# A change to a kernel

A Trainium2 kernel in raw Bass. Each change is traced through the code before it is run; then its result is given, and at the end why.

## The inputs

From the reference program:

~~~python
kernel_name = 'mk_flamingo_gated_d2_seqx_r8_cc2f31'
~~~

The reference program's inputs, by name, type and shape:

~~~text
x: float32 [4, 256, 256]
ctx_512: float32 [4, 256, 64]
g_xattn: float32 [2]
g_ffn: float32 [2]
L0_xattn_Wq: float32 [64, 64]
L0_xattn_Wk: float32 [64, 64]
L0_xattn_gamma_raw: float32 []
L0_ffn_gate_weight: float32 [8, 256]
L0_ffn_gate_up_weights: float32 [8, 352, 256]
L0_ffn_down_weights: float32 [8, 256, 176]
L0_ffn_shared_gate_up: float32 [704, 256]
L0_ffn_shared_down: float32 [256, 352]
L1_xattn_Wq: float32 [2048, 256]
L1_xattn_w_kc_q: float32 [16, 128, 192]
L1_xattn_w_kc_kv: float32 [16, 128, 64]
L1_xattn_W_qr: float32 [16, 192, 64]
L1_xattn_W_kr: float32 [16, 64, 64]
L1_xattn_Wo: float32 [256, 2048]
L1_ffn_gate_w: float32 [256, 16]
L1_ffn_expert_bias: float32 [16]
L1_ffn_shared_gate_w: float32 [256, 128]
L1_ffn_shared_up_w: float32 [256, 128]
L1_ffn_shared_down_w: float32 [128, 256]
L1_ffn_experts_gate_up: float32 [16, 256, 256]
L1_ffn_experts_down: float32 [16, 128, 256]
~~~

## The kernel

This version passes the check below. Parts that the changes do not touch are left out, as marked.

~~~python
from contextlib import ExitStack
import numpy as np
import concourse.bass as bass
from concourse import mybir
F32 = mybir.dt.float32
F32R = mybir.dt.float32r
U32 = mybir.dt.uint32
I32 = mybir.dt.int32
BF16 = mybir.dt.bfloat16
ALU = mybir.AluOpType
ACT = mybir.ActivationFunctionType
AX_X = mybir.AxisListType.X
P = 128
B, S, D = 4, 256, 256
T = B * S
NT = T // P
KD = D // P
# ... lines 18 to 23 left out
NSH = (FS0 + P - 1) // P
N0 = R0 + NSH
# ... lines 26 to 36 left out
H, KH, CQ, R = 16, 128, 192, 64
NPAIR = H // 2
# ... lines 39 to 42 left out
GOFF = KD * 2 * CQ
# ... lines 44 to 46 left out
def build(nc, a, out):
    with ExitStack() as ctx:
# ... lines 49 to 54 left out
        bank = [ctx.enter_context(nc.psum_tensor(f"bank{i}", [P, 512], F32)) for i in range(8)]
# ... lines 56 to 185 left out
        folds = nc.dram_tensor("folds", (NPAIR, P, FW), F32, kind="Internal").ap()
        class Seq:
            def __init__(self, eng, name):
                self.eng, self.sem, self.n = eng, sem(name), 0
# ... lines 190 to 192 left out
            def wait(self):
                self.eng.wait_ge(self.sem, self.n)
# ... lines 195 to 211 left out
        s_f, s_fcp = sems("folds", "done", "parts_copied")
# ... lines 213 to 235 left out
        class Norm:
            def __init__(self, sems_of, i, hf, banks):
                self.i, self.hf, self.banks = i, hf, banks
                self.var, self.root, self.ln, self.tr, self.h, self.l = sems_of
                self.tiles = slice(4 * hf, 4 * hf + 4)
            def stats(self, seq):
# ... lines 242 to 248 left out
                nc.vector.tensor_scalar(var[:, self.tiles], mv[:, self.tiles, 1], EPS, None,
                                        ALU.add).then_inc(self.var, 1)
            def act_root(self, act):
                act.wait_ge(self.var, self.i + 1)
                nc.scalar.activation(root[:, self.tiles], var[:, self.tiles], ACT.Sqrt).then_inc(self.root, 1)
            def scale(self, dve, seq):
# ... lines 255 to 270 left out
            def pe_transpose(self, pe):
# ... lines 272 to 280 left out
            def act_high(self, act):
                for g in range(2):
                    b, h, _ = self.views(g)
                    act.wait_ge(self.tr, 2 * self.i + g + 1)
                    nc.scalar.activation(h, b, ACT.Copy).then_inc(self.h, 1)
            def low(self, dve):
                for g in range(2):
                    b, h, lo = self.views(g)
                    dve.wait_ge(self.h, 2 * self.i + g + 1)
                    nc.vector.tensor_tensor(lo, b, h, ALU.subtract).then_inc(self.l, 1)
            def pe_whole(self, pe):
                pe.wait_ge(self.l, 2 * self.i + 2)
# ... lines 293 to 295 left out
        n_ffn0 = [Norm(later_norm, hf, hf, ((5, 6), (6, 7))[hf]) for hf in range(2)]
        n_att = [Norm(later_norm, 2 + hf, hf, (6, 7)) for hf in range(2)]
        n_ffn1 = [Norm(later_norm, 4 + hf, hf, (0, 1) if hf == 0 else (6, 7)) for hf in range(2)]
# ... lines 299 to 301 left out
        class Router:
            def __init__(self, layer, hf, norm, tbank, lbank, cbank=None):
                self.layer, self.hf, self.norm, self.tbank, self.lbank, self.cbank = layer, hf, norm, tbank, lbank, cbank
                self.ne = (E0, E1)[layer]
                self.lT, self.lTc, self.logit, self.act, self.shift, self.comb, self.cT, self.cTc, self.row, self.rowc = route_sems[layer]
                self.ts = slice(4 * hf, 4 * hf + 4)
                self.lg = bank[lbank][:, 0:4 * self.ne].rearrange("p (t e) -> p t e", e=self.ne)
            def pe_logits(self, pe):
# ... lines 310 to 317 left out
            def act_logits(self, act):
                act.wait_ge(self.lT, self.hf + 1)
                nc.scalar.activation(lgT[0:self.ne, :], bank[self.tbank][0:self.ne, :],
                                     ACT.Copy).then_inc(self.lTc, 1)
            def pe_turn_logits(self, pe):
                pe.wait_ge(self.lTc, self.hf + 1)
                ne = self.ne
                for t in range(4):
                    last = nc.tensor.matmul(bank[self.lbank][:, t * ne:(t + 1) * ne], lgT[0:ne, t * P:(t + 1) * P],
                                            ident[0:ne, 0:ne], start=True, stop=True, is_transpose=True)
                last.then_inc(self.logit, 1)
# ... lines 329 to 346 left out
        def route0_shift(r, dve, seq):
            ts = r.ts
            dve.wait_ge(r.logit, r.hf + 1)
            seq.link(nc.vector.tensor_reduce(rmax[:, ts], r.lg, AX_X, ALU.max))
            nc.vector.tensor_tensor(sel[:, ts, 0:E0], r.lg, wide(rmax[:, ts], E0), ALU.subtract).then_inc(r.shift, 1)
        def route0_choose(r, dve, seq):
# ... lines 353 to 363 left out
        def comb_pe(r, pe):
            pe.wait_ge(r.comb, r.hf + 1)
            for j in range(4):
                last = nc.tensor.matmul(bank[r.cbank][0:E0, j * P:(j + 1) * P], comb[:, 4 * r.hf + j, 0:E0], ident[:],
                                        start=True, stop=True, is_transpose=True)
            last.then_inc(r.cT, 1)
# ... lines 370 to 383 left out
        def choose1(r, dve, seq):
# ... lines 385 to 401 left out
            nc.vector.tensor_tensor(chosen[:, ts, :], ohs[:, ts, 0, :], ohs[:, ts, 1, :],
                                    ALU.add).then_inc(s_chosen, 1)
# ... lines 404 to 491 left out
        def rows_of(dve, seq):
# ... lines 493 to 497 left out
            nc.vector.tensor_tensor(rows_u[:], rows_f[:], past[:], ALU.add).then_inc(s_row_of, 1)
# ... lines 499 to 508 left out
        route = [[Router(0, 0, n_ffn0[0], 5, 6, 7), Router(0, 1, n_ffn0[1], 7, 6, 7)],
                 [Router(1, 0, n_ffn1[0], 1, 2), Router(1, 1, n_ffn1[1], 7, 6)]]
        class Ffn:
            def __init__(self, layer, n, loops):
# ... lines 513 to 521 left out
            def run(self, eng, body, hooks):
                for c in range(2 * self.n - 1):
                    first, count = self.loops[c // self.n]
                    at = c % self.n - first
# ... lines 526 to 534 left out
            def load_gateup(self, sp, st):
                sp.dma_start(raw[st.b][:, 0:GU], self.weights[st.e][:, 0:GU]).then_inc(self.raw_g[st.b], 16)
            def load_down(self, sp, st):
                sp.dma_start(raw[st.b][:, GU:WC], self.weights[st.e][:, GU:WC]).then_inc(self.raw_d[st.b], 16)
# ... lines 539 to 552 left out
            def split_gateup(self, act, st):
                act.wait_ge(self.raw_g[st.b], st.loads * 16)
                nc.scalar.activation(wt_h[st.b][:, 0:GU], raw[st.b][:, 0:GU], ACT.Copy).then_inc(self.wgh, 1)
            def split_down(self, act, st):
                act.wait_ge(self.raw_d[st.b], st.loads * 16)
# ... lines 558 to 561 left out
            def act_high(self, act, st):
                act.wait_ge(self.hid, st.k + 1)
                nc.scalar.activation(hid_h[st.b][:], hid[st.b][:], ACT.Copy).then_inc(self.hh, 1)
# ... lines 565 to 580 left out
            def low(self, eng, vec, st):
                eng.wait_ge(self.hh, st.k + 1)
                vec.tensor_tensor(hid_l[st.b][:], hid[st.b][:], hid_h[st.b][:],
                                        ALU.subtract).then_inc(self.hl, 1)
            def add(self, dve, st):
                dve.wait_ge(self.down, st.k + 1)
                for t in range(4):
                    last = nc.vector.scalar_tensor_tensor(
                        out=x[:, 4 * st.hf + t, :], in0=bank[4 + t // 2][:, (t % 2) * D:(t % 2 + 1) * D],
                        scalar=tg[:, 3:4], in1=x[:, 4 * st.hf + t, :], op0=ALU.mult, op1=ALU.add)
                last.then_inc(self.acc, 1)
# ... lines 592 to 598 left out
            def gateup(self, pe, st):
                for wp, xps in ((wt_h, (xT_h, xT_l)), (wt_l, (xT_h,))):
                    pe.wait_ge(self.wgh if wp is wt_h else self.wgl, st.k + 1)
# ... lines 602 to 616 left out
            def pe_down(self, pe, st):
# ... lines 618 to 620 left out
                for hp, wps in ((hid_h, (wt_h, wt_l)), (hid_l, (wt_h,))):
                    pe.wait_ge(self.hh if hp is hid_h else self.hl, st.k + 1)
# ... lines 623 to 630 left out
            def prog_sp(self, sp, hooks):
# ... lines 632 to 636 left out
                def body(st):
                    if st.loop or st.k + 4 < 2 * self.n:
                        sp.wait_ge(self.wgl, st.k + 3)
                        self.load_gateup(sp, st.plus(4))
                    if st.loop or st.k + 3 < 2 * self.n:
                        sp.wait_ge(self.wdl, st.k + 2)
                        self.load_down(sp, st.plus(3))
                self.run(sp, body, hooks)
            def prog_pool(self, pool, hooks):
                def body(st):
                    if st.loop or st.k + 2 < 2 * self.n:
                        self.low_gateup(pool, st.plus(2))
                    self.low_down(pool, st.plus(1))
                    if self.low_on_pool(st):
                        self.low(pool, nc.gpsimd, st.plus(1))
                self.run(pool, body, hooks)
            def first_lows(self, pool):
                self.low_gateup(pool, Step(self.n, 0))
                self.low_down(pool, Step(self.n, 0))
                self.low_gateup(pool, Step(self.n, 1))
            def prog_act(self, act, hooks, mid):
                def body(st):
                    nx = st.plus(1)
                    if st.loop or st.k + 2 < 2 * self.n:
                        self.split_gateup(act, st.plus(2))
                    self.act_silu(act, nx)
                    if st.loop or st.k:
                        act.wait_ge(self.down, st.k)
                    self.split_down(act, nx)
                    if not st.loop and st.k in mid:
                        mid[st.k]()
                    self.act_high(act, nx)
                self.run(act, body, hooks)
            def first_splits(self, act):
# ... lines 671 to 687 stand in the diff
                    self.hidden(dve, nx)
                    beside(st, 1)
                    if not self.low_on_pool(st):
                        if self.layer == 0 and st.c == N0 - 1:
# ... lines 692 to 697 stand in the diff
                self.n, self.c, self.ii = n, c, ii
                self.loop = ii is not None
                self.hf, self.b = c // n, c % 2
                if self.loop:
                    self.k, self.e, self.loads = ii * 2 + c, ii * 2 + c % n, ii + (c // 2 + 1)
                else:
                    self.k, self.e, self.loads = c, c % n, c // 2 + 1
            def plus(self, d):
                return Step(self.n, self.c + d, self.ii)
        class Blocks:
# ... lines 708 to 720 left out
            def prog_pool(self, pool):
                self.place(pool, 0)
                self.place(pool, 1)
                pool.wait_ge(s_row_of, 1)
                for b in range(NBLK):
                    self.scatter(pool, b)
            def values(self, eng, at, b, top):
                n = min(4, NBLK - b)
                _, got = nc.values_load_multi_w_load_instructions(
                    at[0:1, b:b + n], engines=[eng], min_val=0, max_val=top,
                    skip_runtime_bounds_check_because="the value is held under its limit by the minimum before it")
                return {b + i: v for i, v in enumerate(got)}
# ... lines 733 to 743 left out
            def turn(self, pe, b):
# ... lines 745 to 772 left out
            def prog_pe(self, pe):
# ... lines 774 to 826 left out
            def prog_dve(self, dve):
                for b in range(NBLK + 1):
                    if b >= 1:
                        self.hidden_turned(dve, b - 1)
                    if b < NBLK:
                        self.hidden(dve, b)
            def combine(self, dve, seq):
                for g in range(NT // 2):
                    dve.wait_ge(s_back[g], 32)
                    for t in (2 * g, 2 * g + 1):
                        seq.did(nc.vector.scalar_tensor_tensor(
                            out=x[:, t, :], in0=yback[0][:, t, :], scalar=wts[:, t, 0:1], in1=x[:, t, :],
                            op0=ALU.mult, op1=ALU.add))
                    for t in (2 * g, 2 * g + 1):
                        dve.wait_ge(seq.sem, seq.n - 1)
                        last = nc.vector.scalar_tensor_tensor(
                            out=x[:, t, :], in0=yback[1][:, t, :], scalar=wts[:, t, 1:2], in1=x[:, t, :],
                            op0=ALU.mult, op1=ALU.add)
                        seq.did(last) if t % 2 == 0 else last.then_inc(s_fin, 1)
            def finish_sp(self, sp):
# ... lines 847 to 852 left out
                                         "(t p) d -> p t d", p=P)).then_inc(s_back[g], 16)
                for g in range(NT // 2):
                    sp.wait_ge(s_fin, g + 1)
# ... lines 856 to 862 stand in the diff
        kth, rounds = (TOPK - 1) % 8, (TOPK + 7) // 8
        HN = NT // 2
        def wq_of(b, h, k):
# ... lines 866 to 872 left out
            o = 2 * D + 2 * CQ + 2 * C + h * D
            return pw[b][:, o:o + D]
        def m_of(w, k, j):
# ... lines 876 to 922 stand in the diff
                sp.dma_start(ctx_n[:], a["ctx"]).then_inc(s_ctx, 16)
                sp.dma_start(wqk[:], a["wqk"]).then_inc(s_wqk, 16)
                sp.dma_start(ident[:], a["ident"]).then_inc(s_const, 16)
                sp.dma_start(trigk[:], a["trigk"]).then_inc(s_trigk, 16)
                sp.dma_start(x[:], a["x"]).then_inc(s_x, 16)
                def load_pair(i):
                    pair = (i + 2) % NPAIR
# ... lines 930 to 939 left out
                ffn0.first_loads(sp)
                for i in range(NPAIR - 2):
                    sp.wait_ge(s_f, 3 * (i + 1))
                    load_pair(i + 2)
                    sp.wait_ge(s_fcp, 4 * (i + 1))
                    sp.dma_start(folds[i + 2], w_raw[i % 2][:]).then_inc(s_stored[i % 2], 16)
                def load_folds(i, b):
                    sp.dma_start(w_raw[b][:, 0:GOFF], folds[i][:, 0:GOFF]).then_inc(s_w[b], 16)
                    sp.dma_start(w_raw[b][:, FOFF:FW], folds[i][:, FOFF:FW]).then_inc(s_w[b], 16)
                def load_rope_folds(i, b):
                    sp.dma_start(w_raw[b][:, GOFF:FOFF], folds[i][:, GOFF:FOFF]).then_inc(s_g[b], 16)
                def load_attention():
                    sp.wait_ge(s_upd, B)
                    for b in range(2):
                        sp.wait_ge(s_stored[b], 16 * (NPAIR // 2 - 1))
                    sp.dma_start(cosq[:], a["cosq"]).then_inc(s_trig, 16)
                    sp.dma_start(sinq[:], a["sinq"]).then_inc(s_trig, 16)
                ffn0.prog_sp(sp, {N0: load_attention})
                sp.wait_ge(ffn0.wdl, 2 * N0)
                ffn1.first_loads(sp)
# ... lines 960 to 965 left out
                for i in range(NPAIR - 2, CLEARS):
                    clear_slots(i)
                with sp.Fori(0, (NPAIR - 2) // 2) as ii:
                    for b in range(2):
                        sp.wait_ge(s_wl, ii * (2 * WPARTS) + WPARTS * (b + 1))
                        sp.wait_ge(s_fc, ii * 2 + (b + 1))
                        load_folds(ii * 2 + (b + 2), b)
                        sp.wait_ge(s_rp, ii * (4 * JT) + 2 * JT * (b + 1))
                        load_rope_folds(ii * 2 + (b + 2), b)
                        clear_slots(ii * 2 + b)
                sp.wait_ge(s_rp, NPAIR * 2 * JT)
                sp.dma_start(cst[:], a["route"]).then_inc(s_cst, 16)
# ... lines 978 to 981 left out
            def _(pool):
                nc.gpsimd.memset(hid[0][:], 0.0).then_inc(s_zz, 1)
                nc.gpsimd.memset(blank[:], 0.0).then_inc(s_zz, 1)
                def add_norm(hf):
                    for g in range(2):
# ... lines 987 to 991 left out
                        nc.gpsimd.tensor_tensor(x[:, ts, :], x[:, ts, :], xn[:, ts, :], ALU.add).then_inc(s_x1, 1)
# ... lines 993 to 995 left out
                ffn0.first_lows(pool)
                add_norm(1)
                def low_part(i, b, m):
                    cols = slice(m * WSTEP, (m + 1) * WSTEP)
# ... lines 1000 to 1014 stand in the diff
            def _(pe):
                def fold(i):
                    b = i % 2
                    pe.wait_ge(s_pw[b], 32 * (i // 2 + 1))
                    for k in range(KD):
                        if i:
                            pe.wait_ge(s_fcp, 4 * (i - 1) + k + 1)
# ... lines 1022 to 1025 left out
                    if i:
                        pe.wait_ge(s_fcp, 4 * i)
# ... lines 1028 to 1088 left out
                n_ffn0[0].pe_transpose(pe)
                route[0][0].pe_logits(pe)
                pe.wait_ge(s_ksl, 1)
                ffn0.gateup(pe, ffn0_first)
# ... lines 1093 to 1099 stand in the diff
                def q_step(i, b, n, bk=None):
                    c, j = n // JT, J_OF[n % JT]
                    bk = n % 2 if bk is None else bk
                    if n == 0:
                        pe.wait_ge(s_wl, i * WPARTS + WPARTS)
                    if n >= 2 or not (isinstance(i, int) and i == 0):
                        pe.wait_ge(s_cs, i * 12 + 2 * (n - 1))
                    m = 0
                    for wp, xp in ((w_h, xT_h), (w_h, xT_l), (w_l, xT_h)):
                        for k in range(KD):
                            last = nc.tensor.matmul(bank[bk][:], m_of(wp[b], k, j),
                                                    xp[:, k, c * 512:(c + 1) * 512],
                                                    start=(m == 0), stop=(m == 5))
                            m += 1
                    last.then_inc(s_q, 1)
# ... lines 1115 to 1121 stand in the diff
                    for w in range(2):
                        pe.wait_ge(s_cs, i * 12 + (2 * whole[1] + w + 1))
                        for h, n in enumerate(whole):
# ... lines 1125 to 1128 left out
                        last = nc.tensor.matmul(bank[2][h * C:(h + 1) * C, :], g_of(w_raw[b], 2 + h),
                                                qr[mixed][:, h, :], start=False, stop=True, skip_group_check=True)
                    last.then_inc(s_rp, JT)
# ... lines 1132 to 1138 stand in the diff
                        o = bank[4 + u % 2][:, h * S:(h + 1) * S]
                        q = qs[jb][h][:, u * P:(u + 1) * P]
                        nc.tensor.matmul(o, q, ks_h[:, keys], start=True, stop=False)
# ... lines 1142 to 1153 left out
                def values(j, b):
# ... lines 1155 to 1162 left out
                def project(j, jb, b):
                    if b == 0:
                        pe.wait_ge(s_fc, j + 1)
                    pe.wait_ge(s_xa, j * 4 + (b + 1))
                    pe.wait_ge(s_c, j * 4 + (b + 2))
                    for t in range(2):
# ... lines 1169 to 1208 stand in the diff
                n_ffn1[1].pe_transpose(pe)
                rank_pe(pe, 0)
                route[1][1].pe_logits(pe)
                route[1][1].pe_turn_logits(pe)
                pe.wait_ge(s_slot, 1)
                rank_pe(pe, 1)
                ffn1.gateup(pe, ffn1_second)
                ffn1.pe_down(pe, ffn1_first)
                rows_pe1(pe)
                ffn1.pe_down(pe, ffn1_second)
                pe.wait_ge(ffn1.hid, 2)
                pe.wait_ge(ffn1.acc, 2)
                blocks.prog_pe(pe)
            @block.scalar
            def _(act):
# ... lines 1224 to 1245 left out
                def fold_out(i):
# ... lines 1247 to 1249 left out
                    for k in range(KD):
                        act.wait_ge(s_f, 3 * i + k + 1)
                        nc.scalar.activation(f[:, k * 2 * CQ:(k + 1) * 2 * CQ], bank[2 + k][:, 0:2 * CQ],
                                             ACT.Copy).then_inc(s_fcp, 1)
                    act.wait_ge(s_f, 3 * i + 3)
                    nc.scalar.activation(f[:, GOFF:FOFF], bank[4][:, 0:FOFF - GOFF], ACT.Copy).then_inc(s_fcp, 1)
                    last = nc.scalar.activation(f[:, FOFF:FW], bank[7][:, D:2 * D], ACT.Copy)
                    last.then_inc(s_fcp, 1)
# ... lines 1258 to 1263 left out
                for g in range(NT // 2):
                    nc.scalar.activation(sig[:, 2 * g:2 * g + 2, :], sim[:, 2 * g:2 * g + 2, :],
                                         ACT.Sigmoid, scale=1.0 / 16.0).then_inc(s_sig, 1)
# ... lines 1267 to 1282 left out
                ffn0.act_silu(act, ffn0_first)
                route0_act(route[0][0], act)
                ffn0.act_high(act, ffn0_first)
                fold_out(NPAIR - 2)
                fold_out(NPAIR - 1)
                def q_high(i, b, c):
                    act.wait_ge(s_rp, i * 6 + (3 * c + 3))
                    for h in range(2):
                        last = nc.scalar.activation(qs[b][h][0:C, c * 512:(c + 1) * 512],
                                                    bank[2][h * C:(h + 1) * C, :], ACT.Copy)
                    last.then_inc(s_qh, 1)
                def exps(j, u):
                    act.wait_ge(s_nm, j * 8 + (u + 1))
                    for h in range(2):
                        last = nc.scalar.activation(ex[u % 2][:, h, :], bank[4 + u % 2][:, h * S:(h + 1) * S],
                                                    ACT.Exp, bias=negm[:, u % 2, h:h + 1],
                                                    accum_out=den[:, u % 2, h:h + 1])
                    last.then_inc(s_ex, 1)
                def normalise(j, u):
                    act.wait_ge(s_rd, j * 8 + (u + 1))
                    nc.scalar.activation(pn[u % 2][:, 1, :], ex[u % 2][:, 1, :], ACT.Copy,
                                         scale=rden[:, u % 2, 1:2]).then_inc(s_pn[1], 1)
                def probs_out(j, u):
                    act.wait_ge(s_tr, j * 8 + (u + 1))
                    r = u % 2
                    nc.scalar.activation(pT2[(u // 2) % 2][:, :, :, r * P:(r + 1) * P],
                                         bank[6][:].rearrange("p (h k n) -> p h k n", h=2, k=2),
                                         ACT.Copy).then_inc(s_ev, 1)
                def values_high(j, b):
                    act.wait_ge(s_av, j * 4 + (b + 1))
                    nc.scalar.activation(cv[b % 2][:], bank[7][:, 0:S], ACT.Copy).then_inc(s_c, 1)
                def high_part(i, b, loads, m):
                    cols = slice(m * WSTEP, (m + 1) * WSTEP)
                    if m == 0 and isinstance(i, int) and i < 2:
                        act.wait_ge(s_fcp, 4 * NPAIR)
                    elif m == 0:
                        act.wait_ge(s_w[b], (loads - 1) * 32)
# ... lines 1320 to 1358 stand in the diff
                    ffn1.first_splits(act)
                    ffn1.split_down(act, ffn1_second)
# ... lines 1361 to 1368 stand in the diff
                n_ffn1[1].act_high(act)
                route[1][1].act_logits(act)
                route1_act(route[1][1], act)
                for k in (ffn1_first, ffn1_second):
                    ffn1.act_silu(act, k)
                    ffn1.act_high(act, k)
                blocks.prog_act(act)
            @block.vector
            def _(dve):
# ... lines 1378 to 1380 left out
                c4 = ctx_n[:].rearrange("p (b r) d -> p b r d", b=B)
                k4 = kvc[:].rearrange("p (b r) d -> p b r d", b=B)
                s4 = kvs[:].rearrange("p (b r) d -> p b r d", b=B)
                hc = C // 2
                def tab(which, lo, hi):
                    return trigk[:, which, :, lo:hi].unsqueeze(1).broadcast_to([P, B, 2, hi - lo])
# ... lines 1387 to 1389 left out
                for h in range(2):
                    last = nc.vector.tensor_tensor(kv[:, :, h * C:(h + 1) * C], kvc[:], kvs[:], ALU.add)
# ... lines 1392 to 1416 left out
                def update(g, bk):
                    dve.wait_ge(s_adjT, g + 1)
                    dve.wait_ge(s_x1, g + 1)
                    nc.vector.scalar_tensor_tensor(
                        out=x[:, 2 * g:2 * g + 2, :], in0=bank[bk][:].rearrange("p (t n) -> p t n", t=2),
                        scalar=cc[:, 2:3], in1=x[:, 2 * g:2 * g + 2, :],
                        op0=ALU.mult, op1=ALU.add).then_inc(s_upd, 1)
# ... lines 1424 to 1435 left out
                n_ffn0[0].stats(seq)
                n_ffn0[0].scale(dve, seq)
# ... lines 1438 to 1442 left out
                n_ffn0[0].low(dve)
                n_l0att[1].scale(dve, seq)
                ffn0.hidden(dve, ffn0_first)
                route0_shift(route[0][0], dve, seq)
                ffn0.low(dve, nc.vector, ffn0_first)
                route0_choose(route[0][0], dve, seq)
# ... lines 1449 to 1458 left out
                def topk_round(st, part):
                    if part == 1 and st.c < rounds - 1:
                        find_eight(st.k + 1)
                        if st.loop or st.c < rounds - 2:
# ... lines 1463 to 1467 left out
                def update_second_half():
                    update(2, 6)
# ... lines 1470 to 1478 stand in the diff
                def second_rows():
                    norm_first_half()
                    dve.wait_ge(route[0][1].rowc, 2)
                def first_cos_sin():
# ... lines 1483 to 1489 stand in the diff
                    j = J_OF[n % JT]
                    to = [qr[n][:, w, :].rearrange("p (b s) -> p b s", b=2) for w in range(2)]
# ... lines 1492 to 1503 left out
                def q_low(i, b, c):
                    dve.wait_ge(s_qh, i * 2 + (c + 1))
                    for h in range(2):
                        cols = slice(c * 512, (c + 1) * 512)
                        last = nc.vector.tensor_tensor(qs[b][h][C:P, cols], bank[2][h * C:(h + 1) * C, :],
                                                       qs[b][h][0:C, cols], ALU.subtract)
                    last.then_inc(s_ql, 1)
                def maxima(j, u):
                    dve.wait_ge(s_sc, j * 8 + (u + 1))
                    nc.vector.tensor_reduce(negm[:, u % 2, :], bank[4 + u % 2][:].rearrange(
                        "p (h n) -> p h n", h=2), AX_X, ALU.max, negate=True).then_inc(s_nm, 1)
                def inverse(j, u):
                    dve.wait_ge(s_ex, j * 8 + (u + 1))
                    nc.vector.reciprocal(rden[:, u % 2, :], den[:, u % 2, :]).then_inc(s_rd, 1)
                def normalise(j, u):
                    dve.wait_ge(s_rd, j * 8 + (u + 1))
                    nc.vector.tensor_scalar(pn[u % 2][:, 0, :], ex[u % 2][:, 0, :], rden[:, u % 2, 0:1], None,
                                            ALU.mult).then_inc(s_pn[0], 1)
                def add(j, b):
                    dve.wait_ge(s_y, j * 4 + (b + 1))
                    nc.vector.scalar_tensor_tensor(
# ... lines 1525 to 1565 stand in the diff
                n_ffn1[1].scale(dve, seq)
                choose1(route[1][0], dve, seq)
                n_ffn1[1].low(dve)
                slots(dve, seq, 0)
                choose1(route[1][1], dve, seq)
                slots(dve, seq, 1)
                compact(dve, seq)
                ffn1.hidden(dve, ffn1_first)
                owners(seq)
                ffn1.low(dve, nc.vector, ffn1_first)
                place(dve, seq)
                ffn1.hidden(dve, ffn1_second)
                ffn1.add(dve, ffn1_first)
                rows_of(dve, seq)
                ffn1.low(dve, nc.vector, ffn1_second)
                ffn1.add(dve, ffn1_second)
                pick_weights(seq)
                blocks.prog_dve(dve)
                dve.wait_ge(ffn1.acc, 2)
# ... lines 1585 to 1589 left out
def constants():
    sq, cq = rope_tables(S, CQ)
    half = CQ // 2
    turned = (np.arange(CQ) + half) % CQ
    sign = np.where(np.arange(CQ) < half, 1.0, -1.0).astype(np.float32)
# ... lines 1595 to 1658 left out
        both = [[m, m[:, turned]] for m in qr]
# ... lines 1660 to 1676 left out
~~~

## The check

Each version is built for the chip and then run in the instruction-level simulator with its race detector on. The run must end, and the outputs must be finite and agree with the reference within bounds. A version can fail by a data race, a semaphore race, a deadlock, NaN or inf, wrong values, a read of memory that it has not written, or a refusal by the build. The simulator fills memory that was never written with NaN and refuses most reads of bytes that still belong to an earlier tile.

## Change 1, to the kernel above

~~~diff
--- before.py
+++ after.py
@@ -671,17 +671,22 @@
                 self.split_gateup(act, Step(self.n, 0))
                 self.split_down(act, Step(self.n, 0))
                 self.split_gateup(act, Step(self.n, 1))
-            def prog_pe(self, pe, hooks, mid):
+            def prog_pe(self, pe, hooks, mid, before_turn):
                 def body(st):
+                    turn = not st.loop and st.c == self.n - 1
+                    if turn:
+                        self.pe_down(pe, st)
+                        before_turn()
                     self.gateup(pe, st.plus(1))
                     if not st.loop and st.c in mid:
                         mid[st.c]()
                     if self.layer == 0 and not st.loop and st.e == 0:
                         self.clear_sum(pe, st.hf)
-                    self.pe_down(pe, st)
+                    if not turn:
+                        self.pe_down(pe, st)
                 self.run(pe, body, hooks)
                 self.pe_down(pe, Step(self.n, 2 * self.n - 1))
-            def prog_dve(self, dve, hooks, beside):
+            def prog_dve(self, dve, hooks, beside, before_sum=lambda: None):
                 def body(st):
                     nx = st.plus(1)
                     beside(st, 0)
@@ -692,6 +697,7 @@
                             dve.wait_ge(self.hl, st.k + 1)
                         self.low(dve, nc.vector, nx)
                 self.run(dve, body, hooks)
+                before_sum()
                 self.add_sum(dve, 1)
         class Step:
             def __init__(self, n, c, ii=None):
@@ -856,7 +862,7 @@
                     sp.dma_start(out[:, 2 * g:2 * g + 2, :], x[:, 2 * g:2 * g + 2, :]).then_inc(s_out, 16)
                 sp.wait_ge(s_out, 16 * (NT // 2))
         blocks = Blocks()
-        ffn0 = Ffn(0, N0, ((0, 0), (5, 4)))
+        ffn0 = Ffn(0, N0, ((0, 0), (0, 0)))
         ffn1 = Ffn(1, 1, ())
         ffn0_first, ffn1_first, ffn1_second = Step(N0, 0), Step(1, 0), Step(1, 1)
         s_top, s_rep = sems("topk", "eight_found", "eight_taken")
@@ -876,47 +882,62 @@
             return w[:, k * 2 * CQ + j * P:k * 2 * CQ + (j + 1) * P]
         def g_of(w, j):
             return w[:, GOFF + j * C:GOFF + (j + 1) * C]
-        Q_AT, FIRST_Q_AT = {0: 1, 1: 2, 2: 3, 3: 4, 7: 5}, {0: 1, 1: 2, 4: 3, 5: 4, 7: 5}
         J_OF = (0, 2, 1)
-        EARLY = 11
-        R_AT, FIRST_R_AT = {4: 0, 10: 1}, {2: 0, 9: 1}
-        QH_AT = {6: 0, 11: 1}
+        Q_AT, FIRST_Q_AT = {1: 1, 2: 2, 3: 3, 5: 4, 6: 5}, {1: 2, 4: 3, 5: 4, 6: 5}
+        COS_AT, FIRST_COS_AT = {0: 0, 1: 1, 2: 2, 4: 3, 5: 4, 6: 5}, {1: 2, 4: 3, 5: 4, 6: 5}
+        NEXT_Q_AT, R_AT, FIRST_R_AT = 7, 4, 2
+        Q_OUT_AT, LAST_Q_OUT_AT, F_AT, W_AT = 5, 1, 4, {1: 0, 4: 1}
+        WPARTS, WSTEP = 2, GOFF // 2
+        NU, LAST_SLOTS = NT, 4
         Q3_AT = {m: n for n, m in FIRST_Q_AT.items()}[JT]
-        def is_first(i):
-            return isinstance(i, int) and i == 0
-        def q_of(n, i, do_q):
-            m = (FIRST_Q_AT if is_first(i) else Q_AT).get(n) if do_q else None
-            return None if is_first(i) and m == 1 else m
-        def r_of(n, i, do_q):
-            return (FIRST_R_AT if is_first(i) else R_AT).get(n) if do_q else None
-        def f_here(n, i, do_q):
-            return do_q and n == F_AT and not (isinstance(i, int) and i == 0)
-        def w_here(n, i, do_q):
-            return do_q and n in W_AT and not (isinstance(i, int) and i in (0, NPAIR - 1))
-        def early(n, i, do_q):
-            return do_q and n == EARLY and not (isinstance(i, int) and i == NPAIR - 1)
-        F_AT, W_AT = 3, {2: 0, 6: 1}
-        WPARTS, WSTEP = 2, GOFF // 2
-        LAG = 2
-        SLOTS = 10 + LAG
-        VALUES_AT = {2 * b + 2 + LAG: b for b in range(B)}
-        PROJECT_AT = {2 * b + 3 + LAG: b for b in range(B)}
-        NU = NT
-        def run_pairs(slot, eng, first, tail):
-            for n in range(SLOTS):
+        TURNED, VALUES, PROJECTED = 2, 4, 5
+        class Lap:
+            def __init__(self, i, b, loads, first=False, softmax=True, rest=True, q=True, more=True):
+                self.i, self.b, self.loads, self.first = i, b, loads, first
+                self.softmax, self.rest, self.q, self.more = softmax, rest, q, more
+            def unit(self, n, lag):
+                if n >= lag:
+                    return (self.i - 1, 1 - self.b, n - lag) if self.softmax else None
+                return (self.i - 2, self.b, n - lag + NU) if self.rest else None
+            def batch(self, n, lag):
+                at = self.unit(n, lag)
+                return None if at is None or at[2] % 2 else (at[0], at[1], at[2] // 2)
+            def q_tile(self, n):
+                return (FIRST_Q_AT if self.first else Q_AT).get(n) if self.q else None
+            def cos_tile(self, n):
+                return (FIRST_COS_AT if self.first else COS_AT).get(n) if self.q else None
+            def rope(self, n):
+                if self.q and n == (FIRST_R_AT if self.first else R_AT):
+                    return self.i, self.b, self.loads, 0
+                return (self.i - 1, 1 - self.b, None, 1) if self.softmax and n == 0 else None
+            def q_out(self, n):
+                if self.q and n == Q_OUT_AT:
+                    return self.i, self.b, 0
+                return (self.i - 1, 1 - self.b, 1) if self.softmax and n == LAST_Q_OUT_AT else None
+            def weights(self, n):
+                return W_AT.get(n) if self.more and not self.first else None
+            def projection(self, n):
+                return self.q and n == F_AT and not self.first
+        def run_laps(slot, eng, first, last):
+            for n in range(NU):
                 if n in first:
                     first[n]()
-                slot(n, 0, 0, 1, False, True)
-            with eng.Fori(0, (NPAIR - 2) // 2) as ii:
+                slot(n, Lap(0, 0, 1, first=True, softmax=False, rest=False))
+            for n in range(NU):
+                slot(n, Lap(1, 1, 1, rest=False))
+            with eng.Fori(0, (NPAIR - 4) // 2) as ii:
                 for h in range(2):
-                    for n in range(SLOTS):
-                        slot(n, ii * 2 + (1 + h), (1 + h) % 2, ii + (1 + h), True, True)
-            for n in range(SLOTS):
-                slot(n, NPAIR - 1, (NPAIR - 1) % 2, NPAIR // 2, True, True)
-            for n in range(SLOTS):
-                if n in tail:
-                    tail[n]()
-                slot(n, NPAIR, NPAIR % 2, NPAIR // 2 + 1, True, False)
+                    for n in range(NU):
+                        slot(n, Lap(ii * 2 + (2 + h), h, ii + 2))
+            for i in (NPAIR - 2, NPAIR - 1):
+                for n in range(NU):
+                    slot(n, Lap(i, i % 2, i // 2 + 1, more=i < NPAIR - 1))
+            for n in range(NU):
+                slot(n, Lap(NPAIR, 0, None, q=False, more=False))
+            for n in range(LAST_SLOTS):
+                if n in last:
+                    last[n]()
+                slot(n, Lap(NPAIR + 1, 1, None, q=False, more=False, softmax=False))
         with nc.Block() as block:
             @block.sync
             def _(sp):
@@ -1000,15 +1021,16 @@
                     pool.wait_ge(s_wh, i * WPARTS + (m + 1))
                     nc.gpsimd.tensor_tensor(w_l[b][:, cols], w_raw[b][:, cols], w_h[b][:, cols],
                                             ALU.subtract).then_inc(s_wl, 1)
-                def slot(n, i, b, loads, do_s, do_q):
-                    if w_here(n, i, do_q):
-                        low_part(i + 1, 1 - b, W_AT[n])
+                def slot(n, lap):
+                    m = lap.weights(n)
+                    if m is not None:
+                        low_part(lap.i + 1, 1 - lap.b, m)
                 def first_low_parts(i):
                     for m in range(WPARTS):
                         low_part(i, i, m)
                 pool.wait_ge(ffn0.hl, 1)
-                ffn0.prog_pool(pool, {N0 + 4: lambda: first_low_parts(0), 2 * N0 - 5: lambda: first_low_parts(1)})
-                run_pairs(slot, pool, {SLOTS - 1: lambda: ffn1.first_lows(pool)}, {})
+                ffn0.prog_pool(pool, {N0 + 4: lambda: first_low_parts(0), 2 * N0 - 4: lambda: first_low_parts(1)})
+                run_laps(slot, pool, {NU - 1: lambda: ffn1.first_lows(pool)}, {})
                 ffn1.low_down(pool, ffn1_second)
                 blocks.prog_pool(pool)
             @block.tensor
@@ -1093,7 +1115,10 @@
                 route[0][0].pe_turn_logits(pe)
                 fold(6)
                 fold(7)
-                pe.wait_ge(s_fcp, 4 * NPAIR)
+                pe.wait_ge(s_fcp, 4 * (NPAIR - 1) + KD)
+                def first_comb():
+                    pe.wait_ge(s_fcp, 4 * NPAIR)
+                    comb_pe(route[0][0], pe)
                 def transposed_second_half():
                     add_transposed(2, 6)
                     add_transposed(3, 7)
@@ -1115,7 +1140,7 @@
                 def rope_step(i, b, loads, c):
                     if c == 0:
                         pe.wait_ge(s_g[b], loads * 16)
-                    if not (is_first(i) and c == 0):
+                    if not ((isinstance(i, int) and i == 0) and c == 0):
                         pe.wait_ge(s_ql, i * 2 + c)
                     whole = [c * JT + m for m in range(JT) if J_OF[m] != 1]
                     mixed = [c * JT + m for m in range(JT) if J_OF[m] == 1][0]
@@ -1132,7 +1157,7 @@
                 def scores(j, jb, u):
                     if u % 4 == 0:
                         pe.wait_ge(s_ql, j * 2 + (u // 4 + 1))
-                    if u >= 2:
+                    if u >= 2 or not (isinstance(j, int) and j == 0):
                         pe.wait_ge(s_ex, j * 8 + (u - 1))
                     keys = slice((u // 2) * S, (u // 2 + 1) * S)
                     for h in range(2):
@@ -1169,40 +1194,42 @@
                         last = nc.tensor.matmul(bank[3][:, t * D:(t + 1) * D], cv[b % 2][:, t * P:(t + 1) * P],
                                                 fo[jb][:], start=True, stop=True)
                     last.then_inc(s_y, 1)
-                def slot(n, i, b, loads, do_s, do_q):
-                    j, jb = i - 1, 1 - b
-                    if early(n, i, do_q):
-                        q_step(i + 1, 1 - b, 0)
-                    if do_s and n < NU:
-                        scores(j, jb, n)
-                    r, m = r_of(n, i, do_q), q_of(n, i, do_q)
-                    if r is not None:
-                        rope_step(i, b, loads, r)
-                        if do_s and n in VALUES_AT:
-                            values(j, VALUES_AT[n])
-                    if do_s and LAG <= n < NU + LAG:
-                        transpose_probs(j, n - LAG)
+                def slot(n, lap):
+                    unit, rope, batch = lap.unit(n, 0), lap.rope(n), lap.batch(n, VALUES)
+                    if unit:
+                        scores(*unit)
+                    if rope:
+                        rope_step(*rope)
+                        if batch:
+                            values(batch[0], batch[2])
+                    unit = lap.unit(n, TURNED)
+                    if unit:
+                        transpose_probs(unit[0], unit[2])
+                    m = lap.q_tile(n)
                     if m is not None:
-                        q_step(i, b, m)
-                    if do_s and n in VALUES_AT and r is None:
-                        values(j, VALUES_AT[n])
-                    if do_s and n in PROJECT_AT:
-                        project(j, jb, PROJECT_AT[n])
+                        q_step(lap.i, lap.b, m)
+                    if n == NEXT_Q_AT and lap.more:
+                        q_step(lap.i + 1, 1 - lap.b, 0)
+                    if batch and not rope:
+                        values(batch[0], batch[2])
+                    batch = lap.batch(n, PROJECTED)
+                    if batch:
+                        project(*batch)
                 def first_q_step():
                     n_att[0].pe_whole(pe)
                     q_step(0, 0, 0, 6)
                 pe.wait_ge(s_zr, 1)
                 ffn0.prog_pe(pe, {1: lambda: rows_pe(route[0][0], pe),
-                                  N0 - 4: transposed_second_half, N0 - 2: lambda: n_ffn0[1].pe_transpose(pe),
-                                  N0 - 1: lambda: route[0][1].pe_logits(pe),
+                                  N0 - 4: transposed_second_half,
                                   N0 + 3: lambda: rows_pe(route[0][1], pe),
-                                  N0 + 4: lambda: n_att[0].pe_transpose(pe), 2 * N0 - 4: first_q_step,
-                                  2 * N0 - 3: lambda: q_step(0, 0, 1, 7)},
-                             {0: lambda: comb_pe(route[0][0], pe), N0 - 1: lambda: route[0][1].pe_turn_logits(pe),
-                              N0 + 2: lambda: comb_pe(route[0][1], pe)})
-                run_pairs(slot, pe, {Q3_AT - 1: lambda: n_att[1].pe_transpose(pe),
-                                     Q3_AT: lambda: n_att[1].pe_whole(pe)},
-                          {10: lambda: n_ffn1[0].pe_transpose(pe)})
+                                  2 * N0 - 5: lambda: n_att[0].pe_transpose(pe)},
+                             {0: first_comb, N0 - 2: lambda: n_ffn0[1].pe_transpose(pe),
+                              N0 - 1: lambda: route[0][1].pe_turn_logits(pe),
+                              N0 + 2: lambda: comb_pe(route[0][1], pe), 2 * N0 - 2: first_q_step},
+                             lambda: route[0][1].pe_logits(pe))
+                q_step(0, 0, 1, 7)
+                run_laps(slot, pe, {Q3_AT - 1: lambda: n_att[1].pe_transpose(pe), Q3_AT: lambda: n_att[1].pe_whole(pe)},
+                         {2: lambda: n_ffn1[0].pe_transpose(pe)})
                 route[1][0].pe_logits(pe)
                 route[1][0].pe_turn_logits(pe)
                 ffn1.gateup(pe, ffn1_first)
@@ -1320,39 +1347,44 @@
                     nc.scalar.activation(w_h[b][:, cols], w_raw[b][:, cols], ACT.Copy).then_inc(s_wh, 1)
                 def high_f(i, b):
                     nc.scalar.activation(fo[b][:], w_raw[b][:, FOFF:FW], ACT.Copy).then_inc(s_fc, 1)
-                def slot(n, i, b, loads, do_s, do_q):
-                    j = i - 1
-                    if do_s and 1 <= n <= NU:
-                        normalise(j, n - 1)
-                    if do_s and LAG <= n < NU + LAG:
-                        probs_out(j, n - LAG)
-                    if do_q and n in QH_AT:
-                        q_high(i, b, QH_AT[n])
-                    if do_s and n < NU:
-                        exps(j, n)
-                    if f_here(n, i, do_q):
-                        high_f(i, b)
-                    if w_here(n, i, do_q):
-                        high_part(i + 1, 1 - b, loads + b, W_AT[n])
-                    if do_s and n in VALUES_AT:
-                        values_high(j, VALUES_AT[n])
+                def slot(n, lap):
+                    unit = lap.unit(n, 1)
+                    if unit:
+                        normalise(unit[0], unit[2])
+                    unit = lap.unit(n, TURNED)
+                    if unit:
+                        probs_out(unit[0], unit[2])
+                    half = lap.q_out(n)
+                    if half:
+                        q_high(*half)
+                    unit = lap.unit(n, 0)
+                    if unit:
+                        exps(unit[0], unit[2])
+                    if lap.projection(n):
+                        high_f(lap.i, lap.b)
+                    m = lap.weights(n)
+                    if m is not None:
+                        high_part(lap.i + 1, 1 - lap.b, lap.loads + lap.b, m)
+                    batch = lap.batch(n, VALUES)
+                    if batch:
+                        values_high(batch[0], batch[2])
                 def first_high_parts(i):
                     for m in range(WPARTS):
                         high_part(i, i, 1, m)
                     if i == 0:
                         high_f(0, 0)
-                def after_transposition():
-                    n_att[0].act_high(act)
-                    first_high_parts(0)
                 def second_rows():
                     comb_act(route[0][1], act)
                     rows_act(route[0][1], act)
+                def norm_second_half():
+                    n_ffn0[1].act_high(act)
+                    route[0][1].act_logits(act)
                 ffn0.prog_act(act, {1: lambda: rows_act(route[0][0], act),
-                                    N0 - 3: lambda: n_ffn0[1].act_root(act), N0 - 2: lambda: n_ffn0[1].act_high(act),
-                                    N0 - 1: lambda: route[0][1].act_logits(act),
+                                    N0 - 3: lambda: n_ffn0[1].act_root(act),                                     N0 - 1: norm_second_half,
                                     N0: lambda: route0_act(route[0][1], act),
-                                    N0 + 3: lambda: n_att[0].act_root(act), N0 + 4: after_transposition,
-                                    2 * N0 - 5: lambda: first_high_parts(1)},
+                                    N0 + 3: lambda: n_att[0].act_root(act), N0 + 4: lambda: first_high_parts(0),
+                                    2 * N0 - 5: lambda: n_att[0].act_high(act),
+                                    2 * N0 - 4: lambda: first_high_parts(1)},
                               {0: lambda: comb_act(route[0][0], act), N0 + 2: second_rows})
                 def split_first_tile():
                     act.wait_ge(ffn0.down, 2 * N0)
@@ -1361,8 +1393,8 @@
                 act.sem_inc(s_ev, 1)
                 act.sem_inc(s_c, 1)
                 n_att[1].act_root(act)
-                run_pairs(slot, act, {Q3_AT - 1: lambda: n_att[1].act_high(act), 9: split_first_tile},
-                          {9: lambda: n_ffn1[0].act_root(act), 10: lambda: n_ffn1[0].act_high(act)})
+                run_laps(slot, act, {Q3_AT - 1: lambda: n_att[1].act_high(act), NU - 1: split_first_tile},
+                         {1: lambda: n_ffn1[0].act_root(act), 2: lambda: n_ffn1[0].act_high(act)})
                 n_ffn1[1].act_root(act)
                 route[1][0].act_logits(act)
                 route1_act(route[1][0], act)
@@ -1470,9 +1502,9 @@
                     update(3, 7)
                     dve.wait_ge(s_upd, B)
                     n_ffn0[1].stats(seq)
-                def shift_second_half():
+                def low_second_half():
+                    n_ffn0[1].low(dve)
                     ffn0.add_sum(dve, 0)
-                    route0_shift(route[0][1], dve, seq)
                 def norm_first_half():
                     dve.wait_ge(ffn0.acc, 1)
                     n_att[0].stats(seq)
@@ -1483,7 +1515,7 @@
                     dve.wait_ge(s_trig, 32)
                     cos_sin(0, 0, 6)
                 def cos_sin(i, n, bk=None):
-                    if not is_first(i):
+                    if not (isinstance(i, int) and i == 0):
                         dve.wait_ge(s_rp, i * (2 * JT) + JT * (n // JT) - JT)
                     dve.wait_ge(s_q, i * 6 + (n + 1))
                     q2 = bank[n % 2 if bk is None else bk][:].rearrange("p (b s) -> p b s", b=2)
@@ -1525,41 +1557,41 @@
                         out=x[:, 2 * b:2 * b + 2, :], in0=bank[3][:].rearrange("p (t d) -> p t d", t=2),
                         scalar=tg[:, 1:2], in1=x[:, 2 * b:2 * b + 2, :],
                         op0=ALU.mult, op1=ALU.add).then_inc(s_xa, 1)
-                def slot(n, i, b, loads, do_s, do_q):
-                    j = i - 1
-                    if do_s and 1 <= n <= NU:
-                        inverse(j, n - 1)
-                    if do_s and n < NU:
-                        maxima(j, n)
-                    if do_s and 1 <= n <= NU:
-                        normalise(j, n - 1)
-                    if do_q and n in QH_AT:
-                        q_low(i, b, QH_AT[n])
-                    m = q_of(n, i, do_q)
+                def slot(n, lap):
+                    unit, before = lap.unit(n, 0), lap.unit(n, 1)
+                    if before:
+                        inverse(before[0], before[2])
+                    if unit:
+                        maxima(unit[0], unit[2])
+                    if before:
+                        normalise(before[0], before[2])
+                    half = lap.q_out(n)
+                    if half:
+                        q_low(*half)
+                    m = lap.cos_tile(n)
                     if m is not None:
-                        cos_sin(i, m)
-                    if early(n, i, do_q):
-                        cos_sin(i + 1, 0)
-                    if do_s and n in PROJECT_AT:
-                        add(j, PROJECT_AT[n])
+                        cos_sin(lap.i, m)
+                    batch = lap.batch(n, PROJECTED)
+                    if batch:
+                        add(batch[0], batch[2])
                 find_eight(0)
                 take_eight(0)
                 ffn0.prog_dve(dve, {2: lambda: dve.wait_ge(route[0][0].rowc, 1),
                                     N0 - 5: threshold_second_half, N0 - 4: update_second_half,
-                                    N0 - 3: lambda: n_ffn0[1].scale(dve, seq), N0 - 2: lambda: n_ffn0[1].low(dve),
-                                    N0: shift_second_half, N0 + 1: lambda: route0_choose(route[0][1], dve, seq),
+                                    N0 - 3: lambda: n_ffn0[1].scale(dve, seq), N0 - 1: low_second_half,
+                                    N0: lambda: route0_shift(route[0][1], dve, seq), N0 + 1: lambda: route0_choose(route[0][1], dve, seq),
                                     N0 + 2: second_rows, N0 + 3: lambda: n_att[0].scale(dve, seq),
-                                    N0 + 4: lambda: n_att[0].low(dve), 2 * N0 - 4: first_cos_sin,
-                                    2 * N0 - 3: lambda: cos_sin(0, 1, 7)}, topk_round)
+                                    2 * N0 - 5: lambda: n_att[0].low(dve)}, topk_round, first_cos_sin)
                 dve.sem_inc(s_xa, 1)
                 dve.wait_ge(ffn0.acc, 2)
                 n_att[1].stats(seq)
+                cos_sin(0, 1, 7)
                 n_att[1].scale(dve, seq)
                 def norm_for_ffn():
                     dve.wait_ge(s_xa, (NPAIR - 1) * B + 3)
                     n_ffn1[0].stats(seq)
-                run_pairs(slot, dve, {Q3_AT - 1: lambda: n_att[1].low(dve)},
-                          {8: norm_for_ffn, 9: lambda: n_ffn1[0].scale(dve, seq), 10: lambda: n_ffn1[0].low(dve)})
+                run_laps(slot, dve, {Q3_AT - 1: lambda: n_att[1].low(dve)},
+                         {0: norm_for_ffn, 1: lambda: n_ffn1[0].scale(dve, seq), 2: lambda: n_ffn1[0].low(dve)})
                 dve.wait_ge(s_xa, NPAIR * B + 1)
                 dve.wait_ge(s_rp, NPAIR * 2 * JT)
                 n_ffn1[1].stats(seq)
~~~

### Trace

1. Hunks in order.
- `prog_pe` gains `before_turn`: at `st.c == self.n - 1`, `pe_down(st)` and `before_turn()` precede `gateup`. `prog_dve` gains `before_sum`, run before `add_sum(dve, 1)`.
- `ffn0` loops become `((0, 0), (0, 0))`, so the second half is unrolled.
- Schedule tables, `Lap` and `run_laps` replace the old slots. Eight slots per lap now overlap the softmax of pair i-1, the rest of pair i-2 and the q work of pair i.
- Pool uses `lap.weights`, and one hook moves to `2 * N0 - 4`.
- PE waits `s_fcp` at `4 * (NPAIR - 1) + KD`; `first_comb` takes the full wait. `scores` waits `s_ex` also for u below 2. The slot and hooks change (banks 0 to 7).
- ACT and DVE get new slots and hooks; `cos_sin(0, 1, 7)` moves after `n_att[1].stats`.

2. Early fold wait. Each `fold_out` gives four `s_fcp` increments, two of them for banks 2 and 3. The wait is now 4*7+2 = 30, leaving the copies of banks 4 and 7 pending. `first_comb`, in mid 0, waits 32 before writing bank 7, and `clear_sum` follows it. The banks of `gateup` are in left-out lines. The count fits banks 2 and 3, but that part stays unconfirmed.

3. Can the turn deadlock? At c = N0-1 PE runs `pe_down(N0-1)`. Its high part, split and lows come from the bodies of c = N0-2 on ACT and Pool, and its `hidden` from DVE's. PE transposed `n_ffn0[1]` in mid N0-2, ACT `norm_second_half` does `act_high`, and DVE `low_second_half` does `low`. PE then issues `pe_logits`, which ACT `act_logits` copies out. DVE `add_sum(0)` needs only the down already issued. `gateup(N0)` then feeds DVE `hidden(N0)`, and `pe_turn_logits` waits `lTc`. `route0_shift` at N0 finds its logits. The chain has no backward edge.

4. End of ffn0. `range(2n-1)` ends at c = 2*N0-2, so mid `2 * N0 - 2` is reached. `pe_whole` waits `self.l`, hence banks 6 and 7 have been read by `low`. `q_step(0,0,0,6)` waits `s_wl >= 2`, supplied by the Pool hook N0+4. DVE runs `first_cos_sin` before `add_sum(1)`; its `s_q >= 1` was issued in that PE body. `q_step(0,0,1,7)` follows the final down, and DVE takes it after `acc >= 2`. No circle appears. Do dictionary keys collide? `N0 + 4` and `2 * N0 - 5` already stood together in the ACT dictionary, each with needed work, so they differ.

5. First lap. PE slot 1: q2 (bank 0) waits `s_cs >= 2`, given by cos 0. Slot 2: `rope_step(0,..,0)` waits `s_cs` 5 then 6, given by DVE slot 1 (cos 2), which also covers cos 0 and cos 1 in banks 6 and 7. Only then does slot 3 transpose `n_att[1]` into 6 and 7. Slot 4 runs `pe_whole`, then q3 waiting 4. Slots 5 and 6 wait 6 and 8 (cos 2, cos 3), and slot 7 q(1,0) waits 12-2 = 10 (cos 4, DVE slot 5). Every supplier is in an earlier slot.

6. Middle lap i, q path. q1 to q5 at slots 1, 2, 3, 5, 6 wait 12i+0, 2, 4, 6, 8. Those are cos 5 of i-1, then cos 0, 1, 2, 3 from DVE slots 0, 1, 2, 4. The next q0 waits 12i+10, cos 4 at slot 5. The bank's prior reader is tile n-2, exactly the count waited. Does `cos_sin` overwrite `qr` too early? cos 0 waits `s_rp` 6i-3 (rope half 0 of i-1), and cos 3 waits 6i, the rope at slot 0. It does not.

7. Bank 2. Rope 0 at slot 4 waits `s_ql` 2i, whose last increment is DVE slot 1. Rope 1 at slot 0 of lap i+1 waits 2i+1, from slot 5. `scores` u=0 waits 2j+1 and u=4 waits 2j+2, from slot 1 of the same lap. `qs[b]` is rewritten only after `s_rp` of pair j+2, issued after every score of j; the Trainium skill (TensorE) states that matmuls complete in program order.

8. Lap boundary of the softmax. `scores(j,0)` rewrites bank 4, last read by unit 6 of j-1. The new wait is `s_ex >= 8j-1`, exactly that unit, and u=1 waits 8j. `exps(u)` overwrites `ex[u%2]` after ACT `probs_out(u-2)`, whose `s_tr` comes after both `pn` halves. `den` is covered by ACT `normalise(u-1)` waiting `s_rd`; `negm` by DVE `inverse(u-1)` waiting `s_ex`. NU is 8, so parity continues across laps.

9. `pT2`, `cv`, `fo`. Values run at slots 4, 6, then 0, 2; projections at 5, 7, then 1, 3. `probs_out(j+1,0)` at slot 2 writes `pT2[0]` after values(j,2) at slot 0, in PE order through `s_tr`. Can `high_f(i)` at slot 4 hit `fo[b]` while project(i-2,3) reads it? ACT runs `exps` of unit 4 first. That needs `s_nm`, then `s_sc` from PE slot 4, behind the slot-3 projection. The chain closes it.

10. Weights. `high_part(i+1)` at slot 1 rewrites `w_h[1-b]`, last read by q5 of i-1 at slot 6 of the lap before; `exps` in slot 1 orders it. Load counts: lap 1 gives 2, wait 32 for pair 2. Lap 2 gives 2+0, wait 32 on `s_w[1]` for pair 3. Lap 3 gives 2+1, wait 64. Lap 6 gives 4+0, wait 96 for pair 7, its third load. `s_g` is 1, 1, 2, 2 up to 4, 4. The loop has (8-4)/2 = 2 trips, pairs 2 to 5.

11. SP. `load_rope_folds(p+2)` waits 6(p+1), reached at lap p+1 slot 0. `load_folds(p+2)` sits behind the previous pair's rope wait, lap p slot 0, and is needed at lap p+1 slot 1. No stall for ever.

12. Tail. Lap 8 still has softmax and ropes pair 7 half 1, so `s_rp` reaches 48. DVE hook 0 of lap 9 waits `s_xa >= 31`: initial 1 plus 30 adds through add(7,1), at lap 8 slot 7. ACT root is at 1, scale at 1, PE transpose into banks 0 and 1 at 2, after all `cos_sin`. project(7,2) needs `s_c` 32, met at ACT slot 0; project(7,3) falls at slot 3, inside LAST_SLOTS = 4. The final wait 33 equals 1+32.

13. Names. `is_first`, `SLOTS`, `LAG` and `EARLY` vanish, and the printed uses are all replaced. Left-out lines cannot be checked for others. Tuple arities of `scores`, `project`, `rope_step` and `q_high` match.

14. Weighing. No fault was met. The riskiest access is the rewrite of bank 4 across a lap boundary, closed by `if u >= 2 or not (isinstance(j, int) and j == 0)`; next is `fo[b]`, closed by `exps` standing before `high_f`. The residual doubt is hidden aliasing and left-out waits. The forecast is a pass.

Verdict before the run: it passes the check (chance of passing: 85 in 100).

### Result

The version passed the check.

## Why change 1 passed

A near version failed with a data race:

~~~text
PsumBankConflict: PSUM bank conflict (core 0): PE WRITE(bank5) and the earlier Activation READ(bank5) both use PSUM bank 5, partitions 0-31, and nothing orders them: the earlier instruction is Activation instruction #239 and engine PE is only synchronized with Activation instructions through #237.
Prior Instruction I-5038 : ACT Activation out=[dt.float32@silu1_set+256:[[512, 128], [1, 256]], dt.float32@den_set+3:[[4, 128], [1, 1]]] in=[dt.float32@bank5_set+256:[[512, 128], [1, 256]], dt.float32@negm_set+3:[[4, 128], [1, 1]], 1, 0] func=ActivationFunctionType.Exp  update:S[softmax_exp_ready]++1
[cut]
~~~

From that version to this one:

~~~diff
--- before.py
+++ after.py
@@ -1158,5 +1158,5 @@
                     if u % 4 == 0:
                         pe.wait_ge(s_ql, j * 2 + (u // 4 + 1))
-                    if u >= 2:
+                    if u >= 2 or not (isinstance(j, int) and j == 0):
                         pe.wait_ge(s_ex, j * 8 + (u - 1))
                     keys = slice((u // 2) * S, (u // 2 + 1) * S)
~~~

The easiest break is the lap boundary of the softmax. `TURNED` is 2, so PE slot 1 of a lap issues `scores` for unit 1 of the new pair before `transpose_probs` for unit 7 of the previous pair. `scores` writes `bank[4 + u % 2]`, and for unit 1 that is bank 5, whose last ACT reader is the previous pair's unit 7 in `exps`.

`if u >= 2 or not (isinstance(j, int) and j == 0)` keeps it right. For unit 1, `s_ex` must reach 8j, the count after that unit 7. For unit 0 it must reach 8j-1, unit 6.

The near version has only `if u >= 2`. Its message names the PE write of bank 5 against an Exp that reads bank 5 at +256 and writes `den_set+3`. Those offsets are h = 1 of an odd unit, and the boundary makes unit 7 likely. PE was synchronized only through #237, while the read is #239.

The before code drained units 6 and 7 with `transpose_probs` in slots 8 and 9 of the same lap, ahead of the next pair's scores. The printed waits gave the order there: `project(j, jb, 3)` in slot 11 waits `s_c` at 4j+5, which ACT reaches with `values_high(j, 3)` in slot 10, after `exps` of unit 7. In the new version that projection falls in slot 3 of the next lap, behind the scores of unit 1. The deciding rule, ordering by PSUM bank and partitions, stands in the message and in the Trainium skill (PSUM).

On a chip. No chip run of this version is shown, and a pass in the simulator leaves that open.

The trace in hindsight. The forecast was right, and step 8 decided it: waits of 8j-1 and 8j match units 6 and 7 of the previous pair.

Step 5 says "waits `s_cs` 5 then 6, given by DVE slot 1 (cos 2)", which the printed wait does not show. With `J_OF = (0, 2, 1)`, `whole` is [0, 1] for c = 0, so the printed wait takes 3 then 4, both from cos 1. The matmul on `qr[mixed]` reads tile 2, and a wait of 5 and 6 for it could only stand in the left-out lines. The conclusion that banks 6 and 7 have been read holds either way.

Step 14 ranks bank 4 first; the near run tripped on bank 5, which step 8 covered by "u=1 waits 8j".

Steps 2 and 13 left doubts on unprinted lines, and steps 3, 5 and 8 lean on left-out waits. The pass settles these for the simulator only.

To carry over. When a software pipeline stops draining at the end of each iteration, recheck every wait guarded by "not the first units", and count for the new iteration's first units which reader of each reused PSUM bank is still open.
